# A change to a kernel

A Trainium2 kernel in Tile for eight cores. Each change is traced through the code before it is run; then its result is given, and at the end why.

## The inputs

From the reference program:

~~~python
kernel_name = 'mk_early_fusion_d1_tok_img768_r4_d3c0bb'
~~~

The reference program's inputs, by name, type and shape, before any split over the cores:

~~~text
x: bfloat16 [16, 3, 224, 224]
txt: bfloat16 [16, 128, 192]
L0_tok_W: bfloat16 [192, 768]
L0_tok_b: bfloat16 [192]
L0_tok_class_token: bfloat16 [192]
L0_tok_pos_emb: bfloat16 [197, 192]
L0_attn_sc_token: bfloat16 [1, 196, 192]
L0_attn_W_qkv: bfloat16 [192, 576]
L0_attn_W_proj: bfloat16 [192, 192]
L0_attn_b_proj: bfloat16 [192]
L0_ffn_gate_w: bfloat16 [8, 192]
L0_ffn_w1: bfloat16 [8, 192, 768]
L0_ffn_b1: bfloat16 [8, 768]
L0_ffn_w2: bfloat16 [8, 768, 192]
L0_ffn_b2: bfloat16 [8, 192]
~~~

## The kernel

This version passes the check below.

~~~python
from contextlib import ExitStack
import concourse.bass as bass
from concourse import mybir
from concourse.libnrt import PhysicalAddress, get_dma_mask_from_physical, logical_to_physical_core_id
from concourse.masks import make_identity, make_upper_triangular
BF = mybir.dt.bfloat16
F32 = mybir.dt.float32
I32 = mybir.dt.int32
AF = mybir.ActivationFunctionType
OP = mybir.AluOpType
AX = mybir.AxisListType
D, H, DH, E, HID = 192, 12, 16, 8, 768
NT = (99, 98, 128)
OFF = (226, 0, 98)
NQ, NK = 325, 521
QT = ((0, 128), (128, 128), (256, 69))
KT = ((0, 128), (128, 128), (256, 128), (384, 128), (512, 9))
def input_shard_spec():
    return {
        "x": (("core_a", "core_b", "hbm"), None, None, None),
        "txt": (("core_a", "core_b", "hbm"), None, None),
    }
def kernel(tc, ins, outs):
    nc = tc.nc
    out = outs[0][:]
    ins = {n: v[:] for n, v in ins.items()}
    with tc.sbuf_pool(name="const", bufs=1) as cp:
        k = load_inputs(tc, nc, ins, cp)
        mine = cp.tile([128, 6, D], BF, name="mine")
        good = fast(tc, nc, k, mine, cp)
        n_good = nc.values_load(good, min_val=0, max_val=128)
        with tc.If(n_good < 128, preferred_fallthrough_block=False):
            slow(tc, nc, k, mine)
        gather(tc, nc, out, mine)
def gather(tc, nc, out, mine):
    landing = [nc.dram_tensor("landing%d" % s, [8, 325, D], BF)[:] for s in range(2)]
    ov = out.rearrange("(r s) n d -> s r n d", s=2)
    with tc.collective(replica_groups=[list(range(8))], shared_outs=landing, sems=2) as cc:
        eng = [mybir.EngineType.Pool, mybir.EngineType.SP, mybir.EngineType.Activation]
        for arm in tc.SwitchCoreId(eng):
            rank, root, masks = place(arm)
            for s in range(2):
                to = landing[s][rank]
                m = mine[:, 3 * s:3 * s + 3, :]
                for dst, src in ((to[1:197, :].rearrange("(p t) d -> p (t d)", t=2), m[0:98, 0:2, :].rearrange("p t d -> p (t d)")),
                                 (to[197:325, :], m[:, 2, :]), (to[0:1, :], m[98:99, 0, :])):
                    cc.remote_dma(dst, src, remote_sem=cc.sems[s], pid=root.pnc, routing_id=root.rid,
                                  dma_engine_mask=masks[rank])
            for s in range(2 if rank == 0 else 0):
                cc.wait_inc(cc.sems[s], 3 * sum(m.bit_count() for m in masks), acquire=[landing[s]])
                nc.sync.dma_start(out=ov[s, 0:4], in_=landing[s][0:4])
                nc.scalar.dma_start(out=ov[s, 4:8], in_=landing[s][4:8])
def place(arm):
    rank = arm.logical % 8
    phys = [logical_to_physical_core_id(arm.logical - rank + r, arm.node_id_4, trn_type="TRN2") for r in range(8)]
    root = PhysicalAddress.from_phys(phys[0])
    return rank, root, [get_dma_mask_from_physical(p, phys[0]) for p in phys]
class K:
    pass
def row(v):
    return v.rearrange("(o d) -> o d", o=1)
def load_inputs(tc, nc, ins, cp):
    k = K()
    k.ins = ins
    x = ins["x"]
    k.x = [cp.tile([96, 14, 224], BF, name="x_sb%d" % b) for b in range(2)]
    def load_x(b, hh, eng):
        for c in range(3):
            src = x[b, c].rearrange("(g q) w -> q g w", q=16)
            eng.dma_start(out=k.x[b][32 * c + hh:32 * c + 32:2, :, 0:216], in_=src[:, :, 8 * hh:8 * hh + 216])
    k.w = cp.tile([96, 2, 768], BF, name="w_sb")
    nc.scalar.dma_start(out=k.w[:], in_=ins["L0_tok_W"].rearrange("(a p) f -> p a f", p=96))
    load_x(0, 0, nc.sync)
    load_x(0, 1, nc.scalar)
    k.txt = cp.tile([128, 2, D], BF, name="txt")
    nc.sync.dma_start(out=k.txt[:], in_=ins["txt"].rearrange("b n d -> n b d"))
    k.ident = cp.tile([128, 128], BF, name="ident")
    make_identity(nc, k.ident[:])
    k.bmov = cp.tile([96, D], BF, name="bmov")
    nc.vector.memset(k.bmov[:], 0.0)
    nc.gpsimd.dma_start(out=k.bmov[0:1, :], in_=row(ins["L0_tok_b"]))
    nc.gpsimd.dma_start(out=k.bmov[1:2, :], in_=row(ins["L0_tok_class_token"]))
    k.pos = cp.tile([128, 2, D], BF, name="pos")
    pe = ins["L0_tok_pos_emb"]
    nc.gpsimd.dma_start(out=k.pos[0:98, :, :], in_=pe[1:197, :].rearrange("(p t) d -> p t d", t=2))
    nc.gpsimd.dma_start(out=k.pos[98:99, 0, :], in_=pe[0:1, :])
    k.sc = cp.tile([98, 2, D], BF, name="sc")
    nc.scalar.dma_start(out=k.sc[:], in_=ins["L0_attn_sc_token"][0].rearrange("(a p) d -> p a d", p=98))
    wq = ins["L0_attn_W_qkv"].rearrange("(a p) f -> p a f", p=96)
    k.wqk = cp.tile([96, 2, 4, 128], BF, name="wqk")
    nc.vector.memset(k.wqk[:, :, :, 96:128], 0.0)
    k.wv = cp.tile([96, 2, D], BF, name="wv")
    for a in range(2):
        nc.sync.dma_start(out=k.wqk[:, a, :, 0:96], in_=wq[:, a, 0:2 * D].rearrange("p (i f) -> p i f", f=96))
    nc.sync.dma_start(out=k.wv[:], in_=wq[:, :, 2 * D:3 * D])
    k.gw = cp.tile([8, D], BF, name="gw")
    nc.scalar.dma_start(out=k.gw[:], in_=ins["L0_ffn_gate_w"])
    load_x(1, 0, nc.sync)
    load_x(1, 1, nc.sync)
    k.wp = cp.tile([97, 2, D], BF, name="wp")
    nc.sync.dma_start(out=k.wp[0:96, :, :], in_=ins["L0_attn_W_proj"].rearrange("(a p) f -> p a f", p=96))
    nc.sync.dma_start(out=k.wp[96:97, 1, :], in_=row(ins["L0_attn_b_proj"]))
    k.w1 = cp.tile([97, E, 2, HID], BF, name="w1")
    k.w2 = cp.tile([128, E, 6, D], BF, name="w2")
    k.b2 = cp.tile([128, D], BF, name="b2")
    nc.vector.memset(k.b2[:], 0.0)
    nc.sync.dma_start(out=k.b2[0:8, :], in_=ins["L0_ffn_b2"])
    nc.sync.dma_start(out=k.w1[96:97, :, 1, :], in_=ins["L0_ffn_b1"].flatten().rearrange("(o e f) -> o e f", o=1, e=E))
    for e in range(0, E, 4):
        nc.sync.dma_start(out=k.w1[0:96, e:e + 4, :, :],
                          in_=ins["L0_ffn_w1"][e:e + 4].rearrange("e (a p) f -> p e a f", p=96))
        nc.sync.dma_start(out=k.w2[:, e:e + 4, :, :],
                          in_=ins["L0_ffn_w2"][e:e + 4].rearrange("e (a p) f -> p e a f", p=128))
    return k
def constants(tc, nc, k, cp):
    k.bst = cp.tile([96, 99], BF, name="bst")
    nc.vector.memset(k.bst[:], 0.0)
    nc.vector.memset(k.bst[0:2, 98:99], 1.0)
    nc.vector.memset(k.bst[0:1, 0:98], 1.0)
    nc.vector.memset(k.bst[0:1, 98:99], 0.0)
    k.hm = cp.tile([128, 6], F32, name="hm")
    nc.vector.reduce_sum(k.hm[:], k.ident[:, 0:96].rearrange("p (j d) -> p j d", d=16), axis=AX.X)
    k.bm = cp.tile([108, H], F32, name="bm")
    nc.vector.reduce_sum(k.bm[:], k.ident[0:108, 0:108].rearrange("p (j d) -> p j d", d=9), axis=AX.X)
    k.h0 = cp.tile([128, 6, D], F32, name="h0")
    k.h1 = cp.tile([128, 6, D], F32, name="h1")
    k.tri = cp.tile([128, 128], BF, name="tri")
    k.ones = cp.tile([128, 128], BF, name="ones")
    k.iota = cp.tile([128, 128], BF, name="iota")
    k.io = cp.tile([128, 128], F32, name="io")
    k.rec = cp.tile([128, 2, 2, 3, 6], F32, name="rec")
    k.pm = cp.tile([128, 2, 3, E], F32, name="pm")
def late_constants(nc, k, mine):
    make_upper_triangular(nc, k.tri[:])
    nc.gpsimd.memset(k.ones[:], 1.0)
    nc.gpsimd.iota(k.io[:], pattern=[[1, 128]], base=1, channel_multiplier=0, allow_small_or_imprecise_dtypes=True)
    nc.gpsimd.tensor_copy(k.iota[:], k.io[:])
    nc.gpsimd.memset(k.rec[:], 1.0)
    nc.gpsimd.memset(k.pm[:], 0.0)
    nc.gpsimd.memset(mine[:], 0.0)
def fast(tc, nc, k, mine, cp):
    nc.scalar.preload_act_table_set("natural_log_exp_and_others")
    constants(tc, nc, k, cp)
    with tc.sbuf_pool(name="f_one", bufs=1) as p1, tc.sbuf_pool(name="f_two", bufs=2) as p2, \
            tc.sbuf_pool(name="f_many", bufs=4) as pn, \
            tc.psum_pool(name="f_big", bufs=2) as pb, tc.psum_pool(name="f_acc", bufs=1) as pa, \
            tc.psum_pool(name="f_m", bufs=3) as pm, ExitStack() as ctx:
        f = K()
        f.p1, f.p2, f.pn, f.pb, f.pa, f.pm = p1, p2, pn, pb, pa, pm
        ctx.enter_context(tc.manual_schedule(engines={mybir.EngineType.PE, mybir.EngineType.Activation}))
        warm_up(nc, f, 8)
        buffers(nc, f)
        weights_T(nc, k, f, cp)
        for s in range(2):
            nc.gpsimd.tensor_copy(k.h0[:, s * 3 + 2, :], k.txt[:, s, :])
        for _ in embed(nc, k, f, 0):
            pass
        shared_T(nc, k, f)
        pre = qkv(nc, k, f, 0)
        next(pre)
        shared_keys(nc, k, f)
        for _ in pre:
            pass
        late_constants(nc, k, mine)
        late_buffers(nc, f)
        side = Side()
        for s, i in attention(tc, nc, k, f):
            if (s, i) == (0, 1):
                side.start(embed(nc, k, f, 1), qkv(nc, k, f, 1))
            elif (s, i) == (0, 21):
                side.drain()
            elif (s, i) == (1, 1):
                side.start(post(nc, k, f, 0))
            side.step()
        side.drain()
        side.start(post(nc, k, f, 1))
        for _ in experts(nc, k, f, 0, mine, late=lambda: gates(nc, f, 1)):
            side.step()
        side.drain()
        for _ in experts(nc, k, f, 1, mine):
            pass
        ok = p1.tile([128, 72 + 48], F32, name="ok")
        o1 = p1.tile([128, 72], F32, name="o1")
        rec = k.rec[:].rearrange("p a b c d -> p (a b c d)")
        nc.vector.tensor_scalar(o1[:], rec, 1e-30, None, OP.is_ge)
        nc.vector.scalar_tensor_tensor(ok[:, 0:72], rec, 1e20, o1[:], OP.is_le, OP.mult)
        nc.vector.tensor_scalar(ok[:, 72:120], k.pm[:].rearrange("p a b c -> p (a b c)"), 128.5, None, OP.is_le)
        okp = p1.tile([128, 1], F32, name="okp")
        nc.vector.tensor_reduce(okp[:], ok[:], axis=AX.X, op=OP.min)
        okb = p1.tile([128, 1], BF, name="okb")
        nc.vector.tensor_copy(okb[:], okp[:])
        pg = pm.tile([128, 512], F32, name="m")
        nc.tensor.matmul(pg[:, 0:1], k.ones[:], okb[:], start=True, stop=True)
        good = cp.tile([1, 1], I32, name="good")
        nc.vector.tensor_copy(good[:], pg[0:1, 0:1])
    return good[:]
class Side:
    def __init__(self):
        self.stages, self.wait = [], 0
    def start(self, *stages):
        self.stages, self.wait = list(stages), 0
    def step(self):
        while self.stages and self.wait <= 0:
            self.wait = next(self.stages[0], None)
            if self.wait is None:
                self.stages.pop(0)
                self.wait = 0
        self.wait -= 1
    def drain(self):
        for st in self.stages:
            for _ in st:
                pass
        self.stages = []
def buffers(nc, f):
    p1 = f.p1
    f.kT = [p1.tile([128, 2, NK + 7], BF, name="kT%d" % s) for s in range(2)]
    f.qm = [p1.tile([128, H, NQ + 3], BF, name="qm%d" % s) for s in range(2)]
    f.q = [p1.tile([128, 2, NQ + 3], BF, name="q%d" % s) for s in range(2)]
    f.va = [p1.tile([128, 3, H, 17], BF, name="va%d" % s) for s in range(2)]
    f.oT = [p1.tile([97, 2, NQ], BF, name="oT%d" % s) for s in range(2)]
    f.xn2 = [p1.tile([128, 3, D + 2], BF, name="xn2%d" % s) for s in range(2)]
    f.g = [p1.tile([128, 3, 128], BF, name="g%d" % s) for s in range(2)]
    f.lg = [p1.tile([128, 3, E], F32, name="lg%d" % s) for s in range(2)]
    f.Ps = [p1.tile([128, 3, E, 128], BF, name="P%d" % s) for s in range(2)]
    f.PT = [p1.tile([128, 3, E, 128], BF, name="PT%d" % s) for s in range(2)]
    f.o = [p1.tile([128, 3, D], BF, name="o%d" % s) for s in range(2)]
    f.kl = p1.tile([128, 2, H, 9], BF, name="kl")
    f.vs = p1.tile([128, H, 17], BF, name="vs")
    nc.vector.memset(f.vs[:, :, 16:17], 1.0)
    nc.vector.memset(f.kl[:], 0.0)
    for s in range(2):
        nc.vector.memset(f.va[s][:, :, :, 16:17], 1.0)
def warm_up(nc, f, n):
    z = f.p1.tile([128, 512], BF, name="zero")
    nc.vector.memset(z[:], 0.0)
    m = f.pm.tile([128, 512], F32, name="m")
    for _ in range(n):
        nc.tensor.matmul(m[:], z[:, 0:128], z[:], start=True, stop=True)
def late_buffers(nc, f):
    for s in range(2):
        nc.gpsimd.memset(f.oT[s][96:97, 1, :], 1.0)
        nc.gpsimd.memset(f.xn2[s][:, :, D:D + 2], 1.0)
        nc.gpsimd.memset(f.g[s][:], 0.0)
        nc.gpsimd.memset(f.lg[s][:], 0.0)
def weights_T(nc, k, f, cp):
    k.wT = cp.tile([96, 8, D], BF, name="wT")
    k.gwT = cp.tile([96, 2, 8], BF, name="gwT")
    k.scT = cp.tile([96, 2, 196], BF, name="scT")
    wv = k.w[:].rearrange("e a (q j) -> e a q j", j=8)
    for j2 in range(2):
        m = f.pm.tile([128, 512], F32, name="m")
        pt = m[:].bitcast(BF)
        for jj in range(4):
            for a in range(2):
                nc.tensor.transpose(pt[0:96, jj * D + a * 96:jj * D + (a + 1) * 96], wv[:, a, :, j2 * 4 + jj], k.ident[0:96, 0:96])
        nc.vector.tensor_copy(k.wT[:, 4 * j2:4 * j2 + 4, :].rearrange("p j d -> p (j d)"), pt[0:96, 0:4 * D])
def shared_T(nc, k, f):
    m = f.pm.tile([128, 512], F32, name="m")
    pc = m[:].bitcast(BF)
    for a in range(2):
        for i in range(2):
            nc.tensor.transpose(pc[0:96, a * 196 + i * 98:a * 196 + (i + 1) * 98], k.sc[:, i, a * 96:(a + 1) * 96], k.ident[0:98, 0:98])
        nc.tensor.transpose(pc[0:96, 400 + a * 8:408 + a * 8], k.gw[:, a * 96:(a + 1) * 96], k.ident[0:8, 0:8])
    nc.vector.tensor_copy(k.scT[:].rearrange("p a d -> p (a d)"), pc[0:96, 0:392])
    nc.vector.tensor_copy(k.gwT[:].rearrange("p a d -> p (a d)"), pc[0:96, 400:416])
def shared_keys(nc, k, f):
    f.vl = f.p1.tile([108, H, 17], BF, name="vl")
    xrep = f.p1.tile([96, 2, H, 9], BF, name="xrep")
    for a in range(2):
        nc.gpsimd.tensor_copy(xrep[:, a, :, :], k.scT[:, a:a + 1, 187:196].broadcast_to([96, H, 9]))
    for c in range(2):
        m = f.pm.tile([128, 512], F32, name="m")
        for a in range(2):
            nc.tensor.matmul(m[:, 0:196], k.wqk[:, a, 2 + c, :], k.scT[:, a, :], start=a == 0, stop=a == 1)
        nc.vector.tensor_copy(f.kT[0][:, c, NQ:NK], m[:, 0:196])
        nc.gpsimd.tensor_copy(f.kT[1][:, c, NQ:NK], f.kT[0][:, c, NQ:NK])
        nc.vector.tensor_mul(f.kl[:, c, 6 * c:6 * c + 6, :], f.kT[0][:, c:c + 1, 512:NK].broadcast_to([128, 6, 9]),
                             k.hm[:].unsqueeze(2).broadcast_to([128, 6, 9]))
    m = f.pm.tile([128, 512], F32, name="m")
    for a in range(2):
        nc.tensor.matmul(m[:, 0:D], k.scT[:, a, 59:187], k.wv[:, a, :], start=a == 0, stop=a == 1)
    nc.vector.tensor_copy(f.vs[:, :, 0:16], m[:, 0:D].rearrange("p (h d) -> p h d", d=16))
    m = f.pm.tile([128, 512], F32, name="m")
    for a in range(2):
        nc.tensor.matmul(m[0:108, 0:D], xrep[:, a, :, :].rearrange("p h j -> p (h j)"), k.wv[:, a, :],
                         start=a == 0, stop=a == 1)
    nc.vector.tensor_mul(f.vl[:, :, 0:16], m[0:108, 0:D].rearrange("p (h d) -> p h d", d=16),
                         k.bm[:].unsqueeze(2).broadcast_to([108, H, 16]))
    nc.vector.tensor_copy(f.vl[:, :, 16:17], k.bm[:].unsqueeze(2))
def embed(nc, k, f, s):
    xv = k.x[s][:].rearrange("p g (w j) -> p (g w) j", j=16)
    for t in (1, 0):
        m = f.pm.tile([128, 512], F32, name="m")
        n = NT[t]
        bias = [(k.bst[:, 0:n], k.bmov[:], n)]
        parts = [(xv[:, t:196:2, j], k.wT[:, j, :], 98) for j in range(8)]
        parts = parts + bias if t else bias + parts
        for i, (l, r, rows) in enumerate(parts):
            nc.tensor.matmul(m[0:rows, 0:D], l, r, start=i == 0, stop=i == 8)
        nc.vector.tensor_add(k.h0[0:n, s * 3 + t, :], m[0:n, 0:D], k.pos[0:n, t, :])
        yield 1
def transposed(nc, k, f, src, dst):
    for a in range(2):
        m = f.pm.tile([128, 512], F32, name="m")
        pt = m[:].bitcast(BF)
        for t in range(3):
            n = NT[t]
            nc.tensor.transpose(pt[0:96, OFF[t]:OFF[t] + n], src[0:n, t, a * 96:(a + 1) * 96], k.ident[0:n, 0:n])
        nc.vector.tensor_copy(dst[0:96, a, 0:NQ], pt[0:96, 0:NQ])
def qkv(nc, k, f, s):
    xn = f.p2.tile([128, 3, D], BF, name="xn")
    layernorm(nc, f.p2, k.h0, s, xn, act=s == 0)
    xT = f.p2.tile([96, 2, 384], BF, name="xT")
    nc.gpsimd.tensor_copy(xT[:, :, NQ:384], k.scT[:, :, 0:59])
    yield 5
    transposed(nc, k, f, xn, xT)
    yield 2
    for c in range(2):
        m = f.pm.tile([128, 512], F32, name="m")
        for a in range(2):
            nc.tensor.matmul(m[:, 0:NQ], k.wqk[:, a, c, :], xT[:, a, 0:NQ], start=a == 0, stop=a == 1)
        if s == 0:
            nc.scalar.copy(f.q[s][:, c, 0:NQ], m[:, 0:NQ])
        else:
            nc.vector.tensor_copy(f.q[s][:, c, 0:NQ], m[:, 0:NQ])
        yield 1
        m = f.pm.tile([128, 512], F32, name="m")
        for a in range(2):
            nc.tensor.matmul(m[:, 0:NQ], k.wqk[:, a, 2 + c, :], xT[:, a, 0:NQ], start=a == 0, stop=a == 1)
        nc.vector.tensor_copy(f.kT[s][:, c, 0:NQ], m[:, 0:NQ])
        for j in range(6):
            nc.vector.tensor_scalar_mul(f.qm[s][:, 6 * c + j, 0:NQ], f.q[s][:, c, 0:NQ], k.hm[:, j:j + 1])
        yield 1
    for i in range(3):
        m = f.pm.tile([128, 512], F32, name="m")
        for a in range(2):
            nc.tensor.matmul(m[:, 0:D], xT[:, a, i * 128:(i + 1) * 128], k.wv[:, a, :], start=a == 0, stop=a == 1)
        nc.vector.tensor_copy(f.va[s][:, i, :, 0:16], m[:, 0:D].rearrange("p (h d) -> p h d", d=16))
        yield 1
def attention(tc, nc, k, f):
    units = []
    for s in range(2):
        units.append((s, None, None, None))
        units += [(s, g, hp, kt) for g in range(2) for hp in range(3) for kt in range(4)]
    probs, acc = {}, [None]
    pl = [f.p2.tile([108, NQ], BF, name="pl") for s in range(2)]
    def scores(unit):
        s, g, hp, kt = unit
        u = f.pb.tile([128, 2, 512], F32, name="u")
        if g is None:
            for c in range(2):
                nc.tensor.matmul(u[0:108, 0, 0:NQ], f.kl[:, c, :, :].rearrange("p h j -> p (h j)"), f.q[s][:, c, 0:NQ],
                                 start=c == 0, stop=c == 1)
            nc.scalar.activation(pl[s][:], u[0:108, 0, 0:NQ], AF.Exp, scale=0.25)
            return
        for hh in range(2):
            nc.tensor.matmul(u[:, hh, 0:NQ], f.kT[s][:, g, kt * 128:(kt + 1) * 128], f.qm[s][:, 6 * g + 2 * hp + hh, 0:NQ],
                             start=True, stop=True)
        e = f.pn.tile([128, 2, NQ], BF, name="e")
        nc.scalar.activation(e[:], u[:, :, 0:NQ], AF.Exp, scale=0.25)
        probs[unit] = e
    def values(unit):
        s, g, hp, kt = unit
        if g is None:
            return
        if (hp, kt) == (0, 0):
            bank = f.pa.tile([128, 512], F32, name="acc")
            acc[0] = bank[:, 0:306].rearrange("p (i h d) -> p i h d", i=3, d=17)
            for i, (q0, nq) in enumerate(QT):
                nc.tensor.matmul(acc[0][0:nq, i, :, :].rearrange("p h d -> p (h d)"), pl[s][:, q0:q0 + nq],
                                 f.vl[:, 6 * g:6 * g + 6, :].rearrange("p h d -> p (h d)"), start=i == 0, stop=False,
                                 skip_group_check=True)
        e = probs.pop(unit)
        for hh in range(2):
            h = 2 * hp + hh
            vv = f.va[s][:, kt, 6 * g + h, :] if kt < 3 else f.vs[:, 6 * g + h, :]
            for i, (q0, nq) in enumerate(QT):
                nc.tensor.matmul(acc[0][0:nq, i, h, :], e[:, hh, q0:q0 + nq], vv, start=False,
                                 stop=hp == 2 and kt == 3 and hh == 1, skip_group_check=True)
        if (hp, kt) == (2, 3):
            with tc.high_priority():
                rec = k.rec[:, s, g, :, :]
                ao = f.p2.tile([128, 3, 6, 17], F32, name="ao")
                for i0, i1, n in ((0, 2, 128), (2, 3, 69)):
                    nc.vector.tensor_copy(ao[0:n, i0:i1, :, :], acc[0][0:n, i0:i1, :, :])
                for i0, i1, n in ((0, 2, 128), (2, 3, 69)):
                    nc.vector.reciprocal(rec[0:n, i0:i1, :], ao[0:n, i0:i1, :, 16])
                    for i in range(i0, i1):
                        nc.vector.tensor_mul(f.o[s][0:n, i, 96 * g:96 * g + 96].rearrange("p (h d) -> p h d", d=16),
                                             ao[0:n, i, :, 0:16], rec[0:n, i, :].unsqueeze(2).broadcast_to([n, 6, 16]))
    scores(units[0])
    scores(units[1])
    for i, unit in enumerate(units):
        if i + 2 < len(units):
            scores(units[i + 2])
        values(unit)
        yield divmod(i, 25)
def post(nc, k, f, s):
    oT, xn, g = f.oT[s], f.xn2[s], f.g[s]
    for a in range(2):
        m = f.pm.tile([128, 512], F32, name="m")
        pt = m[:].bitcast(BF)
        for i, (q0, nq) in enumerate(QT):
            nc.tensor.transpose(pt[0:96, q0:q0 + nq], f.o[s][0:nq, i, a * 96:(a + 1) * 96], k.ident[0:nq, 0:nq])
        nc.vector.tensor_copy(oT[0:96, a, :], pt[0:96, 0:NQ])
    yield 2
    for t in range(3):
        i, n = s * 3 + t, NT[t]
        m = f.pm.tile([128, 512], F32, name="m")
        for a in range(2):
            r = 96 + a
            nc.tensor.matmul(m[0:n, 0:D], oT[0:r, a, OFF[t]:OFF[t] + n], k.wp[0:r, a, :], start=a == 0, stop=a == 1)
        nc.vector.tensor_add(k.h1[0:n, i, :], m[0:n, 0:D], k.h0[0:n, i, :])
    layernorm(nc, f.p2, k.h1, s, xn)
    yield 7
    xT = f.p2.tile([96, 2, NQ], BF, name="xT2")
    transposed(nc, k, f, xn, xT)
    yield 2
    pg = f.pm.tile([128, 512], F32, name="m")
    lg = f.lg[s]
    for t in range(3):
        n, c = NT[t], OFF[t]
        for a in range(2):
            nc.tensor.matmul(pg[0:n, t * E:(t + 1) * E], xT[:, a, c:c + n], k.gwT[:, a, :], start=a == 0, stop=a == 1)
    for t in range(3):
        n = NT[t]
        nc.vector.tensor_copy(lg[0:n, t, :], pg[0:n, t * E:(t + 1) * E])
    f.m8 = m8 = f.p2.tile([128, 3, 8], F32, name="m8")
    f.mk = mk = f.p2.tile([128, 3, E], BF, name="mk")
    for t in range(3):
        nc.vector.max(m8[:, t, :], lg[:, t, :])
    nc.vector.tensor_tensor(mk[:], lg[:], m8[:, :, 1:2].broadcast_to([128, 3, E]), OP.is_ge)
    if s == 0:
        gates(nc, f, s)
    yield 3
    pc = f.pm.tile([128, 512], F32, name="m")
    for t in range(3):
        n = NT[t]
        for b in range(t):
            nc.tensor.matmul(pc[0:n, t * E:(t + 1) * E], k.ones[0:NT[b], 0:n], mk[0:NT[b], b, :], start=b == 0, stop=False)
        nc.tensor.matmul(pc[0:n, t * E:(t + 1) * E], k.tri[0:n, 0:n], mk[0:n, t, :], start=t == 0, stop=True)
    pmb = f.p2.tile([128, 3, E], BF, name="pmb")
    for t in range(3):
        n = NT[t]
        nc.vector.tensor_mul(k.pm[0:n, s, t, :], pc[0:n, t * E:(t + 1) * E], mk[0:n, t, :])
    nc.vector.tensor_copy(pmb[:], k.pm[:, s, :, :])
    f.P = P = f.Ps[s]
    for hf in range(2):
        for t in range(3):
            n = NT[t]
            nc.vector.tensor_tensor(P[0:n, t, 4 * hf:4 * hf + 4, :], k.iota[0:n, :].unsqueeze(1).broadcast_to([n, 4, 128]),
                                    pmb[0:n, t, 4 * hf:4 * hf + 4].unsqueeze(2).broadcast_to([n, 4, 128]), OP.is_equal)
    yield 3
    f.xs = f.p2.tile([97, 2, E * 128], BF, name="xs")
    for hf in range(2):
        for a in range(2):
            m = f.pm.tile([128, 512], F32, name="m")
            r = 96 + a
            for t in range(3):
                n = NT[t]
                nc.tensor.matmul(m[0:r, :], xn[0:n, t, a * 96:a * 96 + r], P[0:n, t, 4 * hf:4 * hf + 4, :].rearrange("p e c -> p (e c)"),
                                 start=t == 0, stop=t == 2)
            if s and a:
                nc.scalar.copy(f.xs[0:r, a, hf * 512:(hf + 1) * 512], m[0:r, :])
            else:
                nc.vector.tensor_copy(f.xs[0:r, a, hf * 512:(hf + 1) * 512], m[0:r, :])
            yield 1
    if s == 0:
        slot_weights(nc, k, f, s)
    else:
        for t in range(3):
            slot_transposes(nc, k, f, s, t)
            yield 1
def gates(nc, f, s):
    lg, m8, mk = f.lg[s], f.m8, f.mk
    bc = [128, 3, E]
    ex = f.p2.tile([128, 3, E], F32, name="ex")
    sm = f.p2.tile([128, 2, 3], F32, name="sm")
    nc.vector.tensor_sub(ex[:], lg[:], m8[:, :, 0:1].broadcast_to(bc))
    nc.scalar.activation(ex[:], ex[:], AF.Exp)
    nc.vector.reduce_sum(sm[:, 0, :], ex[:], axis=AX.X)
    nc.vector.tensor_mul(ex[:], ex[:], mk[:])
    nc.vector.reduce_sum(sm[:, 1, :], ex[:], axis=AX.X)
    nc.vector.scalar_tensor_tensor(sm[:, 0, :], sm[:, 0, :], 1e-9, sm[:, 1, :], OP.mult, OP.add)
    nc.vector.reciprocal(sm[:, 1, :], sm[:, 0, :])
    nc.vector.tensor_mul(f.g[s][:, :, 0:E], ex[:], sm[:, 1, :].unsqueeze(2).broadcast_to(bc))
def slot_weights(nc, k, f, s):
    g, P = f.g[s], f.P
    pw = f.pm.tile([128, 512], F32, name="m")
    for e in range(E):
        for t in range(3):
            n = NT[t]
            nc.tensor.matmul(pw[:, e:e + 1], P[0:n, t, e, :], g[0:n, t, e:e + 1], start=t == 0, stop=t == 2)
    f.ws = f.p2.tile([128, E], F32, name="ws")
    nc.vector.tensor_copy(f.ws[:], pw[:, 0:E])
    f.gT = f.p2.tile([128, NQ], BF, name="gT")
    m = f.pm.tile([128, 512], F32, name="m")
    pt = m[:].bitcast(BF)
    for t in range(3):
        n = NT[t]
        nc.tensor.transpose(pt[:, OFF[t]:OFF[t] + n], g[0:n, t, :], k.ident[0:n, 0:n])
    nc.vector.tensor_copy(f.gT[:], pt[:, 0:NQ])
def slot_transposes(nc, k, f, s, t):
    n = NT[t]
    m = f.pm.tile([128, 512], F32, name="m")
    pt = m[:].bitcast(BF).rearrange("p (e c) -> p e c", e=E)
    for x in range(E):
        nc.tensor.transpose(pt[:, x, 0:n], f.Ps[s][0:n, t, x, :], k.ident[0:n, 0:n])
    if s and t < 2:
        nc.vector.tensor_copy(f.PT[s][:, t, :, 0:n], pt[:, :, 0:n])
    else:
        nc.scalar.copy(f.PT[s][:, t, :, 0:n], pt[:, :, 0:n])
def experts(nc, k, f, s, mine, late=None):
    xs = f.xs
    Y = f.p2.tile([128, E, D], BF, name="Y")
    hid = {}
    def first(e):
        u = f.pb.tile([128, 2, 512], F32, name="u")
        for c in range(6):
            for a in range(2):
                r = 96 + a
                nc.tensor.matmul(u[:, c // 3, (c % 3) * 128:(c % 3) * 128 + 128], k.w1[0:r, e, a, c * 128:(c + 1) * 128],
                                 xs[0:r, a, e * 128:(e + 1) * 128], start=a == 0, stop=a == 1)
        hid[e] = f.p2.tile([128, 2, 384], BF, name="hT")
        nc.scalar.activation(hid[e][:], u[:, :, 0:384], AF.Gelu)
    def combine(t, es, m, c, start):
        n = NT[t]
        if start:
            nc.tensor.matmul(m[0:n, c:c + D], f.gT[:, OFF[t]:OFF[t] + n], k.b2[:], start=c == 0, stop=False, skip_group_check=True)
        for e in es:
            nc.tensor.matmul(m[0:n, c:c + D], f.PT[s][:, t, e, 0:n], Y[:, e, :], start=False, stop=e == E - 1, skip_group_check=True)
        if es[-1] == E - 1:
            nc.vector.tensor_add(mine[0:n, s * 3 + t, :], m[0:n, c:c + D], k.h1[0:n, s * 3 + t, :])
    first(0)
    for e in range(E):
        if e + 1 < E:
            first(e + 1)
        if s and e == 0:
            slot_weights(nc, k, f, s)
            both = f.pm.tile([128, 512], F32, name="m")
            last = f.pm.tile([128, 512], F32, name="m")
            sums = ((both, D), (both, 0), (last, 0))
        yield 1
        if s == 0 and e == 6:
            late()
        if s == 0 and 2 <= e < 5:
            slot_transposes(nc, k, f, s, e - 2)
        if e == 0:
            ws = f.ws
        hT = hid.pop(e)
        m = (f.pa if s and e % 2 else f.pm).tile([128, 512], F32, name="acc" if s and e % 2 else "m")
        for c in range(6):
            nc.tensor.matmul(m[:, 0:D], hT[:, c // 3, (c % 3) * 128:(c % 3) * 128 + 128], k.w2[:, e, c, :], start=c == 0, stop=c == 5)
        nc.vector.tensor_scalar_mul(Y[:, e, :], m[:, 0:D], ws[:, e:e + 1])
        if s and e:
            for t in (1, 0, 2):
                combine(t, [e - 1], *sums[t], e == 1)
        yield 1
    for t in (1, 0, 2):
        if s:
            combine(t, [E - 1], *sums[t], False)
        else:
            combine(t, range(E), f.pm.tile([128, 512], F32, name="m"), 0, True)
        yield 1
def layernorm(nc, pool, h, s, xn, act=False):
    mv = pool.tile([128, 3, 2], F32, name="mv")
    nc.vector.memset(mv[:], 1.0)
    for t in range(3):
        st = pool.tile([128, 6], F32, name="st")
        n = NT[t]
        nc.vector.bn_stats(st[0:n, :], h[0:n, 3 * s + t, :])
        nc.vector.bn_aggr(mv[0:n, t, :], st[0:n, :])
    v = pool.tile([128, 3], F32, name="v_eps")
    y = pool.tile([128, 3], F32, name="rs")
    w = pool.tile([128, 3], F32, name="nw")
    nc.vector.tensor_scalar_add(v[:], mv[:, :, 1], 1e-5)
    if act:
        nc.scalar.activation(w[:], v[:], AF.Ln)
        nc.scalar.activation(y[:], w[:], AF.Exp, scale=-0.5)
    else:
        rsqrt(nc, v, y, w)
    for t in range(3):
        n = NT[t]
        nc.vector.tensor_scalar(xn[0:n, t, 0:D], h[0:n, 3 * s + t, :], mv[0:n, t, 0:1], y[0:n, t:t + 1],
                                OP.subtract, OP.mult)
def rsqrt(nc, v, y, w):
    nc.vector.tensor_scalar(w[:].bitcast(I32), v[:].bitcast(I32), 1, None, OP.logical_shift_right)
    nc.vector.tensor_scalar(y[:].bitcast(I32), w[:].bitcast(I32), -1, 0x5f3759df, OP.mult, OP.add)
    for _ in range(2):
        nc.vector.scalar_tensor_tensor(w[:], v[:], -0.5, y[:], OP.mult, OP.mult)
        nc.vector.tensor_mul(w[:], w[:], y[:])
        nc.vector.scalar_tensor_tensor(y[:], w[:], 1.5, y[:], OP.add, OP.mult)
def slow(tc, nc, k, mine):
    with tc.sbuf_pool(name="sl_big", bufs=1) as bp, tc.sbuf_pool(name="sl_work", bufs=2) as wp, \
            tc.psum_pool(name="sl_ps", bufs=1) as ps, tc.psum_pool(name="sl_ps2", bufs=2) as ps2:
        wqk = bp.tile([96, 2, 2, H, 32], BF, name="wqk")
        nc.gpsimd.memset(wqk[:], 0.0)
        for i in range(2):
            for a in range(2):
                for c in range(2):
                    nc.gpsimd.tensor_copy(wqk[:, a, i, 6 * c:6 * c + 6, 0:16],
                                          k.wqk[:, a, 2 * i + c, 0:96].rearrange("p (h d) -> p h d", d=16))
        h1 = bp.tile([128, 6, D], F32, name="h1")
        xn2T = bp.tile([97, 2, 2 * NQ], BF, name="xn2T")
        nc.vector.memset(xn2T[96:97, 1, :], 1.0)
        gate = bp.tile([128, 6, E], F32, name="gate")
        for s in range(2):
            slow_attn(tc, nc, k, s, wqk, h1, xn2T, gate, bp, wp, ps, ps2)
        gb = bp.tile([128, 6, E], BF, name="gb")
        gT = bp.tile([8, 2 * NQ], BF, name="gT")
        acc = bp.tile([128, 6, D], F32, name="acc")
        for i in range(6):
            n, c = NT[i % 3], (i // 3) * NQ + OFF[i % 3]
            nc.vector.tensor_copy(gb[0:n, i, :], gate[0:n, i, :])
            pt = ps2.tile([8, 128], BF, name="pf")
            nc.tensor.transpose(pt[:, 0:n], gb[0:n, i, :], k.ident[0:n, 0:n])
            nc.vector.tensor_copy(gT[:, c:c + n], pt[:, 0:n])
            py = ps2.tile([128, D], F32, name="py")
            nc.tensor.matmul(py[0:n, :], gT[:, c:c + n], k.b2[0:8, :], start=True, stop=True)
            nc.vector.tensor_add(h1[0:n, i, :], py[0:n, :], h1[0:n, i, :])
        for e in range(E):
            hT = wp.tile([128, 6, 2 * NQ], BF, name="hT")
            for f in range(6):
                for s in range(2):
                    pf = ps2.tile([128, NQ], F32, name="pf")
                    for a in range(2):
                        r = 96 + a
                        nc.tensor.matmul(pf[:], k.w1[0:r, e, a, f * 128:(f + 1) * 128],
                                         xn2T[0:r, a, s * NQ:(s + 1) * NQ], start=a == 0, stop=a == 1)
                    nc.scalar.activation(hT[:, f, s * NQ:(s + 1) * NQ], pf[:], AF.Gelu)
            for s in range(2):
                for t in range(3):
                    i, n = s * 3 + t, NT[t]
                    py = ps2.tile([128, D], F32, name="py")
                    c = s * NQ + OFF[t]
                    for f in range(6):
                        nc.tensor.matmul(py[0:n, :], hT[:, f, c:c + n], k.w2[:, e, f, :], start=f == 0, stop=f == 5)
                    prev = h1 if e == 0 else acc
                    nc.vector.scalar_tensor_tensor(acc[0:n, i, :], py[0:n, :], gate[0:n, i, e:e + 1],
                                                   prev[0:n, i, :], OP.mult, OP.add)
        for s in range(2):
            for t in range(3):
                i, n = s * 3 + t, NT[t]
                nc.vector.tensor_copy(mine[0:n, i, :], acc[0:n, i, :])
def slow_attn(tc, nc, k, s, wqk, h1, xn2T, gate, bp, wp, ps, ps2):
    xn = wp.tile([128, 3, D], BF, name="xn")
    layernorm(nc, wp, k.h0, s, xn)
    xT = wp.tile([96, 2, NK], BF, name="xT")
    for a in range(2):
        pt = ps2.tile([96, NQ], BF, name="pf")
        for t in range(3):
            n = NT[t]
            nc.tensor.transpose(pt[:, OFF[t]:OFF[t] + n], xn[0:n, t, a * 96:(a + 1) * 96], k.ident[0:n, 0:n])
        nc.vector.tensor_copy(xT[:, a, 0:NQ], pt[:])
    nc.vector.tensor_copy(xT[:, :, NQ:NK], k.scT[:])
    qT = wp.tile([128, 3, NQ], BF, name="qT")
    kT = wp.tile([128, 3, NK], BF, name="kT")
    for g in range(3):
        pq = ps2.tile([128, NQ], F32, name="pf")
        for a in range(2):
            nc.tensor.matmul(pq[:], wqk[:, a, 0, 4 * g:4 * g + 4, :].rearrange("p h d -> p (h d)"), xT[:, a, 0:NQ], start=a == 0, stop=a == 1)
        nc.vector.tensor_copy(qT[:, g, :], pq[:])
        for c0, c1 in ((0, 512), (512, NK)):
            pk = ps2.tile([128, c1 - c0], F32, name="pf")
            for a in range(2):
                nc.tensor.matmul(pk[:], wqk[:, a, 1, 4 * g:4 * g + 4, :].rearrange("p h d -> p (h d)"), xT[:, a, c0:c1], start=a == 0, stop=a == 1)
            nc.vector.tensor_copy(kT[:, g, c0:c1], pk[:])
    v = wp.tile([128, 5, D], BF, name="v")
    for i, (c, n) in enumerate(KT):
        pv = ps2.tile([128, D], F32, name="py")
        for a in range(2):
            nc.tensor.matmul(pv[0:n, :], xT[:, a, c:c + n], k.wv[:, a, :], start=a == 0, stop=a == 1)
        nc.vector.tensor_copy(v[0:n, i, :], pv[0:n, :])
    oT = wp.tile([97, 2, NQ], BF, name="oT")
    nc.vector.memset(oT[96:97, 1, :], 1.0)
    for q0, nq in QT:
        o = wp.tile([128, D], BF, name="o")
        for h in range(H):
            g, j = divmod(h, 4)
            p = slice(32 * j, 32 * j + 32)
            sc = ps.tile([128, 1024], F32, name="sc")
            for c0, c1 in ((0, 512), (512, NK)):
                nc.tensor.matmul(sc[0:nq, c0:c1], qT[p, g, q0:q0 + nq], kT[p, g, c0:c1], start=True, stop=True)
            mx = wp.tile([128, 4], F32, name="mx")
            nc.vector.reduce_max(mx[0:nq, 0:1], sc[0:nq, 0:NK], axis=AX.X)
            nc.vector.tensor_scalar_mul(mx[0:nq, 1:2], mx[0:nq, 0:1], -0.25)
            pr = wp.tile([128, NK], BF, name="pr")
            nc.scalar.activation(pr[0:nq, :], sc[0:nq, 0:NK], AF.Exp, bias=mx[0:nq, 1:2], scale=0.25,
                                 accum_out=mx[0:nq, 2:3])
            nc.vector.reciprocal(mx[0:nq, 3:4], mx[0:nq, 2:3])
            pp = ps.tile([128, 5, 128], BF, name="pp")
            pT = wp.tile([128, 5, 128], BF, name="pT")
            for i, (c, n) in enumerate(KT):
                nc.tensor.transpose(pp[0:n, i, 0:nq], pr[0:nq, c:c + n], k.ident[0:nq, 0:nq])
            nc.vector.tensor_copy(pT[:, 0:4, 0:nq], pp[:, 0:4, 0:nq])
            nc.vector.tensor_copy(pT[0:9, 4, 0:nq], pp[0:9, 4, 0:nq])
            po = ps2.tile([128, D], F32, name="py")
            for i, (c, n) in enumerate(KT):
                nc.tensor.matmul(po[0:nq, 0:16], pT[0:n, i, 0:nq], v[0:n, i, 16 * h:16 * h + 16], start=i == 0, stop=i == 4)
            nc.vector.tensor_scalar_mul(o[0:nq, 16 * h:16 * h + 16], po[0:nq, 0:16], mx[0:nq, 3:4])
        for a in range(2):
            pt = ps2.tile([96, 128], BF, name="pf")
            nc.tensor.transpose(pt[:, 0:nq], o[0:nq, a * 96:(a + 1) * 96], k.ident[0:nq, 0:nq])
            nc.vector.tensor_copy(oT[0:96, a, q0:q0 + nq], pt[:, 0:nq])
    for t in range(3):
        i, n = s * 3 + t, NT[t]
        pp2 = ps2.tile([128, D], F32, name="py")
        for a in range(2):
            r = 96 + a
            nc.tensor.matmul(pp2[0:n, :], oT[0:r, a, OFF[t]:OFF[t] + n], k.wp[0:r, a, :], start=a == 0, stop=a == 1)
        nc.vector.tensor_add(h1[0:n, i, :], pp2[0:n, :], k.h0[0:n, i, :])
    xn2 = wp.tile([128, 3, D], BF, name="xn2")
    layernorm(nc, wp, h1, s, xn2)
    for a in range(2):
        pt = ps2.tile([96, NQ], BF, name="pf")
        for t in range(3):
            n = NT[t]
            nc.tensor.transpose(pt[:, OFF[t]:OFF[t] + n], xn2[0:n, t, a * 96:(a + 1) * 96], k.ident[0:n, 0:n])
        nc.vector.tensor_copy(xn2T[0:96, a, s * NQ:(s + 1) * NQ], pt[:])
    for t in range(3):
        n = NT[t]
        pg = ps2.tile([128, E], F32, name="py")
        c = s * NQ + OFF[t]
        for a in range(2):
            nc.tensor.matmul(pg[0:n, :], xn2T[0:96, a, c:c + n], k.gwT[:, a, :], start=a == 0, stop=a == 1)
        gating(nc, wp, pg, n, gate[:, s * 3 + t, :])
def gating(nc, wp, pg, n, g):
    lg = wp.tile([128, E], F32, name="lg")
    m8 = wp.tile([128, 8], F32, name="m8")
    ex = wp.tile([128, E], F32, name="ex")
    mk = wp.tile([128, E], F32, name="mk")
    sm = wp.tile([128, 4], F32, name="sm")
    nc.vector.tensor_copy(lg[0:n, :], pg[0:n, :])
    nc.vector.max(m8[0:n, :], lg[0:n, :])
    nc.vector.tensor_scalar(ex[0:n, :], lg[0:n, :], m8[0:n, 0:1], None, OP.subtract)
    nc.scalar.activation(ex[0:n, :], ex[0:n, :], AF.Exp, accum_out=sm[0:n, 0:1])
    nc.vector.tensor_scalar(mk[0:n, :], lg[0:n, :], m8[0:n, 1:2], None, OP.is_ge)
    nc.vector.tensor_mul(ex[0:n, :], ex[0:n, :], mk[0:n, :])
    nc.vector.reduce_sum(sm[0:n, 1:2], ex[0:n, :], axis=AX.X)
    nc.vector.scalar_tensor_tensor(sm[0:n, 2:3], sm[0:n, 0:1], 1e-9, sm[0:n, 1:2], OP.mult, OP.add)
    nc.vector.reciprocal(sm[0:n, 3:4], sm[0:n, 2:3])
    nc.vector.tensor_scalar_mul(g[0:n, :], ex[0:n, :], sm[0:n, 3:4])
~~~

## The check

Each version is built for the chip and then run in the instruction-level simulator with its race detector on. The run must end, and the outputs must be finite and agree with the reference within bounds. A version can fail by a data race, a semaphore race, a deadlock, NaN or inf, wrong values, a read of memory that it has not written, or a refusal by the build. The simulator fills memory that was never written with NaN and refuses most reads of bytes that still belong to an earlier tile. Tile gives a tile its slot at its first write; tiles of one tag take their slots in the order in which the code first writes them, while other ready work may be reordered; a deadlock over slots is found when the kernel is built.

## Change 1, to the kernel above

~~~diff
--- before.py
+++ after.py
@@ -5,7 +5,6 @@
 from concourse.masks import make_identity, make_upper_triangular
 BF = mybir.dt.bfloat16
 F32 = mybir.dt.float32
-I32 = mybir.dt.int32
 AF = mybir.ActivationFunctionType
 OP = mybir.AluOpType
 AX = mybir.AxisListType
@@ -148,19 +147,25 @@
         f = K()
         f.p1, f.p2, f.pn, f.pb, f.pa, f.pm = p1, p2, pn, pb, pa, pm
         ctx.enter_context(tc.manual_schedule(engines={mybir.EngineType.PE, mybir.EngineType.Activation}))
-        warm_up(nc, f, 8)
+        f.zero = p1.tile([128, 512], BF, name="zero")
+        nc.vector.memset(f.zero[:], 0.0)
+        f.rest = pa.tile([128, 512], F32, name="acc")
+        busy(nc, f, 10)
         buffers(nc, f)
         weights_T(nc, k, f, cp)
         for s in range(2):
             nc.gpsimd.tensor_copy(k.h0[:, s * 3 + 2, :], k.txt[:, s, :])
+        busy(nc, f, 4)
         for _ in embed(nc, k, f, 0):
             pass
         shared_T(nc, k, f)
         pre = qkv(nc, k, f, 0)
         next(pre)
+        busy(nc, f, 4)
         shared_keys(nc, k, f)
+        busy(nc, f, 6)
         for _ in pre:
-            pass
+            busy(nc, f, 1)
         late_constants(nc, k, mine)
         late_buffers(nc, f)
         side = Side()
@@ -191,7 +196,7 @@
         nc.vector.tensor_copy(okb[:], okp[:])
         pg = pm.tile([128, 512], F32, name="m")
         nc.tensor.matmul(pg[:, 0:1], k.ones[:], okb[:], start=True, stop=True)
-        good = cp.tile([1, 1], I32, name="good")
+        good = cp.tile([1, 1], mybir.dt.int32, name="good")
         nc.vector.tensor_copy(good[:], pg[0:1, 0:1])
     return good[:]
 class Side:
@@ -230,12 +235,9 @@
     nc.vector.memset(f.kl[:], 0.0)
     for s in range(2):
         nc.vector.memset(f.va[s][:, :, :, 16:17], 1.0)
-def warm_up(nc, f, n):
-    z = f.p1.tile([128, 512], BF, name="zero")
-    nc.vector.memset(z[:], 0.0)
-    m = f.pm.tile([128, 512], F32, name="m")
+def busy(nc, f, n, cols=512):
     for _ in range(n):
-        nc.tensor.matmul(m[:], z[:, 0:128], z[:], start=True, stop=True)
+        nc.tensor.matmul(f.rest[:, 0:cols], f.zero[:, 0:128], f.zero[:, 0:cols], start=True, stop=True)
 def late_buffers(nc, f):
     for s in range(2):
         nc.gpsimd.memset(f.oT[s][96:97, 1, :], 1.0)
@@ -253,6 +255,7 @@
         for jj in range(4):
             for a in range(2):
                 nc.tensor.transpose(pt[0:96, jj * D + a * 96:jj * D + (a + 1) * 96], wv[:, a, :, j2 * 4 + jj], k.ident[0:96, 0:96])
+                busy(nc, f, 1, 128)
         nc.vector.tensor_copy(k.wT[:, 4 * j2:4 * j2 + 4, :].rearrange("p j d -> p (j d)"), pt[0:96, 0:4 * D])
 def shared_T(nc, k, f):
     m = f.pm.tile([128, 512], F32, name="m")
@@ -297,6 +300,8 @@
         parts = parts + bias if t else bias + parts
         for i, (l, r, rows) in enumerate(parts):
             nc.tensor.matmul(m[0:rows, 0:D], l, r, start=i == 0, stop=i == 8)
+            if s == 0:
+                busy(nc, f, 1, 128)
         nc.vector.tensor_add(k.h0[0:n, s * 3 + t, :], m[0:n, 0:D], k.pos[0:n, t, :])
         yield 1
 def transposed(nc, k, f, src, dst):
@@ -309,7 +314,7 @@
         nc.vector.tensor_copy(dst[0:96, a, 0:NQ], pt[0:96, 0:NQ])
 def qkv(nc, k, f, s):
     xn = f.p2.tile([128, 3, D], BF, name="xn")
-    layernorm(nc, f.p2, k.h0, s, xn, act=s == 0)
+    layernorm(nc, f.p2, k.h0, s, xn)
     xT = f.p2.tile([96, 2, 384], BF, name="xT")
     nc.gpsimd.tensor_copy(xT[:, :, NQ:384], k.scT[:, :, 0:59])
     yield 5
@@ -430,9 +435,11 @@
     for t in range(3):
         nc.vector.max(m8[:, t, :], lg[:, t, :])
     nc.vector.tensor_tensor(mk[:], lg[:], m8[:, :, 1:2].broadcast_to([128, 3, E]), OP.is_ge)
+    f.ex = f.p2.tile([128, 3, E], F32, name="ex")
+    nc.vector.tensor_sub(f.ex[:], lg[:], m8[:, :, 0:1].broadcast_to([128, 3, E]))
+    yield 3
     if s == 0:
         gates(nc, f, s)
-    yield 3
     pc = f.pm.tile([128, 512], F32, name="m")
     for t in range(3):
         n = NT[t]
@@ -472,12 +479,13 @@
             slot_transposes(nc, k, f, s, t)
             yield 1
 def gates(nc, f, s):
-    lg, m8, mk = f.lg[s], f.m8, f.mk
+    mk = f.mk
     bc = [128, 3, E]
-    ex = f.p2.tile([128, 3, E], F32, name="ex")
+    ex = f.ex
     sm = f.p2.tile([128, 2, 3], F32, name="sm")
-    nc.vector.tensor_sub(ex[:], lg[:], m8[:, :, 0:1].broadcast_to(bc))
     nc.scalar.activation(ex[:], ex[:], AF.Exp)
+    if s:
+        nc.scalar.preload_act_table_set("gelu_and_others")
     nc.vector.reduce_sum(sm[:, 0, :], ex[:], axis=AX.X)
     nc.vector.tensor_mul(ex[:], ex[:], mk[:])
     nc.vector.reduce_sum(sm[:, 1, :], ex[:], axis=AX.X)
@@ -560,9 +568,12 @@
         if s:
             combine(t, [E - 1], *sums[t], False)
         else:
-            combine(t, range(E), f.pm.tile([128, 512], F32, name="m"), 0, True)
+            if t == 1:
+                u = f.pb.tile([128, 2, 512], F32, name="u")
+            where = f.pa.tile([128, 512], F32, name="acc") if t == 2 else u[:, t, :]
+            combine(t, range(E), where, 0, True)
         yield 1
-def layernorm(nc, pool, h, s, xn, act=False):
+def layernorm(nc, pool, h, s, xn):
     mv = pool.tile([128, 3, 2], F32, name="mv")
     nc.vector.memset(mv[:], 1.0)
     for t in range(3):
@@ -570,26 +581,12 @@
         n = NT[t]
         nc.vector.bn_stats(st[0:n, :], h[0:n, 3 * s + t, :])
         nc.vector.bn_aggr(mv[0:n, t, :], st[0:n, :])
-    v = pool.tile([128, 3], F32, name="v_eps")
     y = pool.tile([128, 3], F32, name="rs")
-    w = pool.tile([128, 3], F32, name="nw")
-    nc.vector.tensor_scalar_add(v[:], mv[:, :, 1], 1e-5)
-    if act:
-        nc.scalar.activation(w[:], v[:], AF.Ln)
-        nc.scalar.activation(y[:], w[:], AF.Exp, scale=-0.5)
-    else:
-        rsqrt(nc, v, y, w)
+    nc.gpsimd.tensor_scalar(y[:], mv[:, :, 1], 1e-5, -0.5, OP.add, OP.pow)
     for t in range(3):
         n = NT[t]
         nc.vector.tensor_scalar(xn[0:n, t, 0:D], h[0:n, 3 * s + t, :], mv[0:n, t, 0:1], y[0:n, t:t + 1],
                                 OP.subtract, OP.mult)
-def rsqrt(nc, v, y, w):
-    nc.vector.tensor_scalar(w[:].bitcast(I32), v[:].bitcast(I32), 1, None, OP.logical_shift_right)
-    nc.vector.tensor_scalar(y[:].bitcast(I32), w[:].bitcast(I32), -1, 0x5f3759df, OP.mult, OP.add)
-    for _ in range(2):
-        nc.vector.scalar_tensor_tensor(w[:], v[:], -0.5, y[:], OP.mult, OP.mult)
-        nc.vector.tensor_mul(w[:], w[:], y[:])
-        nc.vector.scalar_tensor_tensor(y[:], w[:], 1.5, y[:], OP.add, OP.mult)
 def slow(tc, nc, k, mine):
     with tc.sbuf_pool(name="sl_big", bufs=1) as bp, tc.sbuf_pool(name="sl_work", bufs=2) as wp, \
             tc.psum_pool(name="sl_ps", bufs=1) as ps, tc.psum_pool(name="sl_ps2", bufs=2) as ps2:
~~~

### Trace

1. Hunks in order.
 - `I32` is deleted; `good` uses `mybir.dt.int32`.
 - `fast`: `f.zero` (p1, SBUF), `f.rest` (pa, tag `acc`, one bank), and calls to `busy` of 10, 4, 4, 6 and one per trip of `pre`.
 - `warm_up` becomes `busy`, writing `f.rest[:, 0:cols]`.
 - `weights_T` and `embed` (s == 0): one 128-column `busy` after each transpose or matmul.
 - `qkv`: the `act` argument goes.
 - `post`: `f.ex` (p2, tag `ex`) is written before `yield 3`; `gates(0)` moves after it.
 - `gates`: takes `f.ex`; preloads the gelu set for s = 1.
 - `experts`, s = 0 tail: `pm` tiles are replaced by one `u` (pb, two banks) and one `acc` (pa).
 - `layernorm`: Ln/Exp and `rsqrt` are replaced by `nc.gpsimd.tensor_scalar(... OP.add, OP.pow)`.

2. Names. The old uses of `I32` were `good` and the bitcasts in `rsqrt`. The first is replaced and the second is removed with its function. `slow` and `gating` use only `F32` and `BF`. The two `layernorm` calls in `slow_attn` and the one in `post` pass five positional arguments, and `qkv` now does too. `gates` keeps `mk`, `bc`, `ex`, `sm`; its remaining lines no longer mention `lg` or `m8`.

3. PSUM total. `pb` is 2 tiles of [128, 2, 512] F32, or 4096 bytes per partition each: 4 banks. `pa` is 1 and `pm` is 3. The sum is 8 banks of 8, as before.

4. Does `f.rest` keep the only `acc` slot from attention's `bank`? Its accessors are the `busy` calls. In code order the last is in `for _ in pre: busy(nc, f, 1)`. `embed(nc, k, f, 1)` runs later inside `side`, but its call is under `if s == 0`, and `weights_T` runs once. `attention` first writes `bank` in `values` of unit (0,0,0,0), after all of those. The release of `f.rest` thus depends only on earlier PE matmuls, and PE follows code order under `manual_schedule`. There is no cycle.

5. Do the interleaved matmuls damage an open accumulation? In `embed`, parts i = 0..8 accumulate into an `m` tile of `pm` while `busy` with `start=True` hits `f.rest`. The Trainium skill's PSUM page says that a `first_mm` clears bits only in the 2 KiB bank holding its own output. `f.rest` fills one bank of its own (512 × 4 = 2048 bytes), so `m`'s bits stay. The transposes in `weights_T` do not accumulate, and also sit in another bank.

6. Operands of `busy`: `f.zero[:, 0:128]` and `f.zero[:, 0:cols]`, BF, all 512 columns memset before the first call. `f.rest` is never read, so its contents reach no output. Columns: 512 and 128, at most one bank.

7. Is `f.ex` written before each `gates`? For s = 0, `nc.vector.tensor_sub(f.ex[:], ...)` precedes `yield 3`, and `gates` follows on resumption of the same generator. `post(1)` starts only after `side.drain()`, so `f.ex` and `f.mk` are still set 0's. The sources are complete: `f.lg[s]` is memset over all 128 rows in `late_buffers`, and `m8` is computed over all rows for t = 0..2.

8. For s = 1, `late` is called in `experts(0)` at e == 6 after the first yield there, that is after 2·6 + 1 = 13 steps of `side`. Running `post(1)` by hand: step 1 yields 2 (wait 1 left), step 2 counts to 0, step 3 runs projection and layernorm and yields 7 (6 left), steps 4 to 9 count down, step 10 transposes and yields 2, step 11 counts to 0, step 12 runs the gating logits, `mk` and `f.ex`, yields 3. Step 13 only counts. So `late` finds set 1's `f.ex` and `f.mk`, with one step to spare. Wait numbers in the generator are unchanged; only what sits on each side of `yield 3` moved, and for s = 1 `gates` is not called there.

9. Is `f.g[0]` ready for its reader? `gates(0)` now precedes the prefix-count matmuls in code order, and `slot_weights` at the end of `post(0)` reads `g`. Tile supplies the dependency. Tag `ex` has two slots and two tiles, so nothing waits.

10. Activation tables. In `gates(1)` the preload follows the Exp in Activation's code order. Later ACT work in `fast` is copies and Gelu: `first(7)` was issued before `late`, and set 1's calls come after it. Set 0's `Gelu` calls before `late` rely on the builder's own loads, as did the earlier code. Copy is a filler of every set on the skill's ScalarE page, and `gelu_and_others` is a name listed there. No Exp follows in `fast`; `slow` uses Exp, where the compiler places loads before each activation that needs one.

11. Tail of `experts(0)`, order t = 1, 0, 2. At t == 1 `u` is created; `u[:, 1, :]` takes set 1's bank, then `u[:, 0, :]` the other, then `acc` at t == 2. `u` stays a local between trips, and `first` has its own local of that name. `combine` slices `m[0:n, 0:192]` of a [128, 512] view: legal. Its first matmul has `start=c == 0`, true with c = 0, each in a separate bank, so no group clears another.

12. Slots of tag `u`: ..., first(6), first(7), tail `u`, then set 1's first(0), first(1). The tail waits for Gelu of first(6), already issued on ACT. Set 1's first(0) waits for Gelu of first(7). Its first(1) waits for the two `tensor_add`s of t = 1 and 0, whose inputs are earlier PE matmuls. Tag `acc`: attention's last `bank` (read into `ao`), the t = 2 tile, then set 1's odd-e tiles. Each waits only on earlier work. `pm` in set 1 still holds `both`, `last` and one rotating tile: 3.

13. Does GpSimd's new instruction touch PSUM or unwritten bytes? `mv` and `y` are SBUF F32. `mv` is memset to 1.0 over all rows before `bn_aggr` fills n rows, so rows past n give (1 + 1e-5)^-0.5, finite. For valid rows variance is nonnegative and (var + 1e-5)^-0.5 is the wanted reciprocal root. DVE's read of `y` crosses engines and Tile orders it. The Trainium skill does not say whether GpSimd offers power; the printed lines give no sign of refusal, so some risk stays.

14. SBUF: `v_eps` and `nw` (small) go, `f.zero` replaces an equal `zero`, `ex` keeps its tag. No growth worth a sum.

15. Weighing: no fault was followed to a failure. The riskiest new access is the reuse of the lone `acc` bank by `f.rest`, closed by `if s == 0:` in `embed`, which ends all writes before `bank`; next is `f.ex` for s = 1, ready at step 12 of 13. The GpSimd power operation is the remaining doubt. The version is expected to pass.

Verdict before the run: it passes the check (chance of passing: 88 in 100).

### Result

The version was refused by the build.

~~~text
AssertionError: tensor_scalar on nc.gpsimd: op0=add and op1=pow must each be one of bypass, add, subtract, mult, max, min, is_equal, is_gt, is_ge, is_le, is_lt, the Pool engine's TENSOR_SCALAR op set (neuron-cc: NCC_IXCG966 "Instruction engine check failed (Pool)"; a bit-vector op pair is a Vector-engine-only form there, NCC_IBIR766). not_equal and the bit-vector ops run on nc.vector.tensor_scalar; divide, pow, mod and abs_max on neither engine's tensor_scalar
~~~

## Trying a fix

The message refuses a tensor_scalar on nc.gpsimd with op0=add and op1=pow: the Pool op set holds add but not pow. The only such line is the one in `layernorm`, `nc.gpsimd.tensor_scalar(y[:], mv[:, :, 1], 1e-5, -0.5, OP.add, OP.pow)`, which the change put in place of the Ln/Exp pair and `rsqrt`. Step 13 left this open as a risk. The message also says that pow is on neither engine's tensor_scalar, so moving the line to nc.vector would not help. A repair has to form the reciprocal root from accepted operations; to keep the change's aim it should do so without Activation, since the change took Ln/Exp out of `layernorm`. The Vector `rsqrt` of the passing version does so. Its shift is a bit-vector op and has to stay on Vector. One edit in `layernorm` serves all four callers.

~~~diff
--- before.py
+++ after.py
@@ -583,9 +583,20 @@
         nc.vector.bn_aggr(mv[0:n, t, :], st[0:n, :])
     y = pool.tile([128, 3], F32, name="rs")
-    nc.gpsimd.tensor_scalar(y[:], mv[:, :, 1], 1e-5, -0.5, OP.add, OP.pow)
+    v = pool.tile([128, 3], F32, name="v_eps")
+    w = pool.tile([128, 3], F32, name="nw")
+    nc.vector.tensor_scalar_add(v[:], mv[:, :, 1], 1e-5)
+    rsqrt(nc, v, y, w)
     for t in range(3):
         n = NT[t]
         nc.vector.tensor_scalar(xn[0:n, t, 0:D], h[0:n, 3 * s + t, :], mv[0:n, t, 0:1], y[0:n, t:t + 1],
                                 OP.subtract, OP.mult)
+def rsqrt(nc, v, y, w):
+    i32 = mybir.dt.int32
+    nc.vector.tensor_scalar(w[:].bitcast(i32), v[:].bitcast(i32), 1, None, OP.logical_shift_right)
+    nc.vector.tensor_scalar(y[:].bitcast(i32), w[:].bitcast(i32), -1, 0x5f3759df, OP.mult, OP.add)
+    for _ in range(2):
+        nc.vector.scalar_tensor_tensor(w[:], v[:], -0.5, y[:], OP.mult, OP.mult)
+        nc.vector.tensor_mul(w[:], w[:], y[:])
+        nc.vector.scalar_tensor_tensor(y[:], w[:], 1.5, y[:], OP.add, OP.mult)
 def slow(tc, nc, k, mine):
     with tc.sbuf_pool(name="sl_big", bufs=1) as bp, tc.sbuf_pool(name="sl_work", bufs=2) as wp, \
~~~

No pow is left in the kernel, and every operation of the restored sequence passed the check before in `post` and in set 1's `qkv`. Only set 0's `qkv` is new to it, with the same shapes and two Newton steps. The two small tiles use space that the passing version also used. The remaining risk is a fault that the early refusal hid: the `acc` bank shared by `busy`, the moved gates, the gelu preload or the expert tail. Chance of passing: 88 in 100.

The patched version passed the check.

The run confirms that the refusal is gone and that nothing behind it fails the check; the patched version was not run on a chip. The patch cures the fault and adds no other order. It gives up the single Pool instruction and puts the root back on Vector, with two extra tiles. Activation stays out of `layernorm`. The other hunks passed only together, so none of them is shown to be right by itself.

## Why change 1 failed

Each op of a two-op `tensor_scalar` on Pool has to be in the set that the builder's message lists, and the set is a property of the instruction and the engine, not of the operands. Before the change no printed `tensor_scalar` ran on Pool: the root came from Ln and Exp on Activation, or from `rsqrt` on Vector, whose shift, multiplies and adds are accepted there.

On a chip. The build refuses this version, so no program exists and nothing reaches a chip.

The trace in hindsight. Step 13 reached the deciding line and misjudged it. It checked the memory, the fill of `mv` and the value of the power, then wrote that "the printed lines give no sign of refusal". It thereby let an unconfirmed op on a new engine pass as a small risk, and step 15 ranked the `acc` bank reuse above it. The printed kernel gave a warning: it uses no `OP.pow` anywhere, and every `tensor_scalar` in it runs on `nc.vector`. That showed the form had no precedent, though it did not prove a refusal; the op list itself appears only in the message.

Step 8's margin holds on recount: `f.ex` is written in step 12, and `late` comes after 13. In step 11 the phrase "set 1's bank" for `u[:, 1, :]` is wrong; it is the second bank of the tail's `u`. That slip has no bearing on the refusal, and the patched version passed with that tail unchanged.

To carry over. When a change moves arithmetic to `nc.gpsimd.tensor_scalar`, check each of its two ops against the Pool op set for that instruction; pow is refused there, and by the message on `nc.vector.tensor_scalar` as well.
